# A change to a kernel

A Trainium2 kernel in raw Bass. Each change is traced through the code before it is run; then its result is given, and at the end why.

## The inputs

From the reference program:

~~~python
kernel_name = 'mk_xattn_ffn_d2_seqx_r4_552c55'
~~~

The reference program's inputs, by name, type and shape:

~~~text
x: float32 [4, 512, 256]
ctx_1024: float32 [4, 1601, 256]
mask_BxSxS2_bk1: bool [4, 512, 1601]
L0_xattn_W_kv: float32 [256, 512]
L0_xattn_b_kv: float32 [512]
L0_xattn_W_q: float32 [256, 256]
L0_xattn_b_q: float32 [256]
L0_xattn_W1: float32 [256, 1024]
L0_xattn_b1: float32 [1024]
L0_xattn_W2: float32 [1024, 256]
L0_xattn_b2: float32 [256]
L0_ffn_norm_w: float32 [256]
L0_ffn_gate_w: float32 [8, 256]
L0_ffn_gate_b: float32 [8]
L0_ffn_mlp1_w: float32 [8, 512, 256]
L0_ffn_mlp1_b: float32 [8, 512]
L0_ffn_mlp2_w: float32 [8, 256, 256]
L0_ffn_mlp2_b: float32 [8, 256]
L1_xattn_Wq: float32 [256, 1024]
L1_xattn_Wk: float32 [256, 1024]
L1_xattn_Wv: float32 [256, 1024]
L1_xattn_Wo: float32 [1024, 256]
L1_xattn_bo: float32 [256]
L1_ffn_router_w: float32 [256, 64]
L1_ffn_router_b: float32 [64]
L1_ffn_w1: float32 [64, 256, 64]
L1_ffn_b1: float32 [64, 64]
L1_ffn_w2: float32 [64, 64, 256]
L1_ffn_b2: float32 [64, 256]
L1_ffn_sw1: float32 [2, 256, 512]
L1_ffn_sb1: float32 [2, 512]
L1_ffn_sw2: float32 [2, 512, 256]
L1_ffn_sb2: float32 [2, 256]
~~~

## The kernel

This version passes the check below. Parts that the changes do not touch are left out, as marked.

~~~python
from contextlib import ExitStack
import concourse.bass as bass
from concourse import mybir
F32 = mybir.dt.float32
BF16 = mybir.dt.bfloat16
F32R = mybir.dt.float32r
U8 = mybir.dt.uint8
I32 = mybir.dt.int32
U32 = mybir.dt.uint32
ACT = mybir.ActivationFunctionType
ALU = mybir.AluOpType
AX = mybir.AxisListType
P = 128
B, S, D = 4, 512, 256
S2 = 1601
KD = D // P
QT = S // P
NT = B * QT
# ... lines 19 to 21 left out
E0, I0 = 8, 256
GR = 2
GT = NT // GR
NB = (GT * P * 2 + E0 * (P - 1)) // P
NCH = -(-NB // 4)
OWN = 14
# ... lines 28 to 40 left out
LIMIT, ALPHA = 7.0, 1.702
# ... lines 42 to 57 left out
def build_program(nc, x, ctxT, ctx, mask, cols, rows, l0_wqT, l0_wkT, l0_wv, l0_w1, l0_w2, gate_wT,
                  mlp1, mlp2, mlp1_bT, mlp2_b, l1_wp, router_w, l1_w1, l1_w2, l1_b2, out):
    with ExitStack() as ctx_all:
        def sem(name):
            return ctx_all.enter_context(nc.semaphore(name))
        def keep(name, shape, dt=F32):
            return ctx_all.enter_context(nc.sbuf_tensor(name, shape, dt))
        def arena():
            stack = ExitStack()
            def sb(name, shape, dt=F32):
                return stack.enter_context(nc.sbuf_tensor(name, shape, dt))
            return stack, sb
        X = keep("X", [P, NT, D])
        ident = keep("ident", [P, P])
        halfneg = keep("halfneg", [P, NT])
        C = keep("C", [P, NCOLS])
        R = keep("R", [P, NROWS])
# ... lines 75 to 80 stand in the diff
        mv = keep("mv", [P, NT, 2])
        ve = keep("ve", [P, NT])
        rs = keep("rs", [P, NT])
# ... lines 84 to 86 left out
        e_at = keep("e_at", [P, GR, 2, GT], I32)
        e_wk = keep("e_wk", [P, NT, 2])
        fl_a = keep("fl_a", [P, NT])
        fl_b = keep("fl_b", [P, NT])
        fl_s = keep("fl_s", [P, 2])
        PS = ctx_all.enter_context(nc.psum_tensor("PS", [P, 8, 512], F32))
# ... lines 93 to 99 left out
        stR, sb = arena()
# ... lines 101 to 106 left out
        b_d = sb("b_d", [P, NT])
        e_own = [sb(f"e_own{k}", [P, NT, E0]) for k in range(2)]
        e_c = sb("e_c", [P, 4, 4 + GT, E0])
# ... lines 110 to 116 stand in the diff
        e_col = sb("e_col", [E0, 1])
        e_thr = sb("e_thr", [E0, E0])
# ... lines 119 to 124 left out
        e_ge = sb("e_ge", [E0, NB])
        stR.close()
        stY, sb = arena()
        e_late = sb("e_late", [P, 2, QT, D])
        stY.close()
        stW, sb = arena()
# ... lines 131 to 133 left out
        stA, sb = arena()
# ... lines 135 to 155 left out
        with ExitStack() as first_use:
            a_raw = first_use.enter_context(nc.sbuf_tensor("a_raw", [P, 3, KD, D], F32))
        a_u = [sb(f"a_u{h}", [P, KD, S], F32R) for h in range(2)]
        stA.close()
        stB, sb = arena()
        memM["w1"].append([sb(f"m_w1{h}1", [P, KD, 512], F32R) for h in range(2)])
        memM["w2"].append([sb(f"m_w2{h}1", [P, 4, D], F32R) for h in range(2)])
        memM["hf"] = sb("m_hf", [P, 4, 512])
        memM["h"] = [[sb(f"m_h{h}{i}", [P, 4, 512], F32R) for h in range(2)] for i in range(2)]
        e_H = sb("e_H", [P, NT, D])
        e_w1 = sb("e_w1", [P, E0, KD, 512])
        e_w2 = sb("e_w2", [P, E0, 2, D])
# ... lines 168 to 178 stand in the diff
        stW.close()
        stD, sb = arena()
        d_w1r, d_w2r = sb("d_w1r", [P, KD, 512]), sb("d_w2r", [P, 4, D])
        d_lt = [sb("d_lt0", [E1, 512])]
        d_ts = sb("d_ts", [P, NT])
        d_rts = sb("d_rts", [P, NT])
        d_w1 = [[sb(f"d_w1{h}0", [P, KD, 512], F32R) for h in range(2)]]
        d_w2 = [[sb(f"d_w2{h}0", [P, 4, D], F32R) for h in range(2)]]
        d_w1.append([sb(f"d_w1{h}1", [P, KD, 512], F32R) for h in range(2)])
        d_w2.append([sb(f"d_w2{h}1", [P, 4, D], F32R) for h in range(2)])
# ... lines 189 to 218 left out
        stC, sb = arena()
        PG = 4
# ... lines 221 to 223 left out
        c_wo_raw = sb("c_wo_raw", [P, D])
        c_gap = sb("c_gap", [P, 256])
# ... lines 226 to 233 stand in the diff
        e_zt = [sbe(f"e_zt{i}", [P, KD, P]) for i in range(3)]
        e_h = [sbe(f"e_h{i}", [P, D]) for i in range(2)]
        e_ht = [sbe(f"e_ht{i}", [P, 2, P]) for i in range(2)]
# ... lines 237 to 239 left out
        stE.close()
# ... lines 241 to 243 left out
        c_mw = sb("c_mw", [P, NT, WIN], BF16)
        c_v.append(sb("c_v1", [P, 4, PG * P]))
# ... lines 246 to 253 left out
        stG, sb = arena()
# ... lines 255 to 262 left out
        x_done = {i: sem(f"x_done{i}") for i in (0, 1, 3)}
        LN = {k: sem("ln_" + k) for k in ("moments", "ve", "rstd", "z", "turned", "hi", "lo", "shift", "h",
                                          "zadd")}
# ... lines 266 to 268 left out
        def wait_past(eng, s, value):
            if isinstance(value, int) and value <= 0:
                return
            eng.wait_ge(s, value)
# ... lines 273 to 341 left out
        def ln_dve(dve, s, after=None, batches=range(B)):
# ... lines 343 to 349 left out
        def ln_pe(pe, s, after=None, batches=range(B)):
# ... lines 351 to 355 left out
        def ln_act(act, s, after=None, batches=range(B)):
# ... lines 357 to 693 left out
                dve.tensor_reduce(a_mx[:, i:i + 1], PS[:, 0:4, 0:CW + 1], AX.XY, ALU.max).then_inc(A["own"], 1)
# ... lines 695 to 776 left out
        def ffn_sems(tag, *own):
            return {k: sem(tag + "_" + k) for k in ("w_in", "w1_hi", "w2_hi", "w_lo", "h", "h_hi", "h_lo", "y", *own)}
        SPLIT_AT = 1
        def split_act(act, F, mem):
            def split(g, wpar):
                act.wait_ge(F["w_in"], g * 32 + 32)
                wait_past(act, F["y"], (g - 1) * B)
                act.activation(mem["w1"][wpar][0][:, :, :], mem["w1r"][:, :, :], ACT.Copy).then_inc(F["w1_hi"], 1)
            return split
        def split_pool(pool, F, mem):
            def split(g, wpar):
                pool.wait_ge(F["w_in"], g * 32 + 32)
# ... lines 789 to 800 left out
        def dense_high(act, g):
            act.wait_ge(M["w_in"], g * 32 + 32)
# ... lines 803 to 807 left out
            act.activation(memM["w1"][g][0][:, :, :], memM["w1r"][:, :, :], ACT.Copy).then_inc(M["w1_hi"], 1)
            act.activation(memM["w2"][g][0][:, :, :], memM["w2r"][:, :, :], ACT.Copy).then_inc(M["w2_hi"], 1)
        def dense_low(dve, g):
            dve.wait_ge(M["w1_hi"], g + 1)
            dve.tensor_tensor(memM["w1"][g][1][:, :, :], memM["w1r"][:, :, :], memM["w1"][g][0][:, :, :].bitcast(F32),
                              ALU.subtract).then_inc(M["w_lo"], 1)
            dve.wait_ge(M["w2_hi"], g + 1)
            dve.tensor_tensor(memM["w2"][g][1][:, :, :], memM["w2r"][:, :, :], memM["w2"][g][0][:, :, :].bitcast(F32),
                              ALU.subtract).then_inc(M["w_lo"], 1)
        def load_weights(sp, F, mem, w1, w2, g):
            sp.dma_start(mem["w1r"][:, :, :], w1[g].rearrange("(k p) n -> p k n", p=P)).then_inc(F["w_in"], 16)
            sp.dma_start(mem["w2r"][:, :, :], w2[g].rearrange("(k p) n -> p k n", p=P)).then_inc(F["w_in"], 16)
        def high_hidden(eng, F, mem, u, b, m, KTH, ready, source_unit=None):
            eng.wait_ge(ready, (u if source_unit is None else source_unit) * KTH + m + 1)
            wait_past(eng, F["y"], u - 1)
            if eng is nc.scalar:
                i = eng.activation(mem["h"][b % 2][0][:, m, :], mem["hf"][:, m, :], ACT.Copy)
# ... lines 825 to 830 left out
                              mem["h"][b % 2][0][:, m, :].bitcast(F32), ALU.subtract).then_inc(F["h_lo"], 1)
        M = ffn_sems("m", "act")
# ... lines 833 to 839 stand in the diff
        NY = 4
        PL = 16
        PLAN = [g * PL for g in range(GR)]
        def chunk_of(q):
            g, n = q // NB, q % NB
            return g * NCH + n // 4, n % 4
        def chunk_blocks(c):
            g, a = c // NCH, c % NCH * 4
            return range(g * NB + a, g * NB + min(a + 4, NB))
# ... lines 849 to 855 stand in the diff
            return {k: sem("c" + tag + k) for k in (
                "w_in", "w_hi", "w_lo", "q", "q_hi", "q_lo", "k", "k_hi", "k_lo", "v", "v_out", "s", "min", "exp", "rl",
# ... lines 858 to 888 left out
        def early_high(act, k, which, i):
# ... lines 890 to 894 left out
            act.wait_ge(M["y"], MU)
            act.activation(into[0], raw, ACT.Copy).then_inc(PF["hi"], 1)
# ... lines 897 to 903 left out
        def m_sync(sp, g):
            wait_past(sp, M["w_lo"], g * 2)
# ... lines 906 to 912 stand in the diff
            def load_biases(g):
# ... lines 914 to 919 stand in the diff
                if c >= 2:
                    sp.wait_ge(SP_["t"], chunk_blocks(c - 2)[-1] + 1)
                else:
                    sp.wait_ge(M["y"], MU)
                qs = chunk_blocks(c)
                n0 = qs[0] % NB
# ... lines 926 to 940 stand in the diff
                    for b in range(2):
                        early_mask(sp, b)
                c, n = chunk_of(q)
                if n == 0 and c + 2 < GR * NCH:
                    load_chunk(c + 2)
                sp.wait_ge(SP_["y_out"], q + 1)
                sp.dma_start(ys[q // NB][q % NB * P:(q % NB + 1) * P], e_y[q % NY][:, :]).then_inc(SP_[f"stored{q % NY}"], 16)
        def m_hidden(pe, v, tick=None):
            b, g = v // 2, v % 2
            pe.wait_ge(M["w_lo"], g * 2 + 2)
            pe.wait_ge(A["o_lo"], (b + 1) * KD)
            for m in range(4):
                if v == 0:
                    pe.wait_ge(A["t_out_dve"], NT * len(TG))
                else:
                    pe.wait_ge(M["act"], (v - 1) * 4 + m + 1)
# ... lines 957 to 959 left out
                last.then_inc(M["h"], 1)
                if tick:
                    tick(m)
        def m_gelu(act, v, ms=range(4)):
            for m in ms:
                act.wait_ge(M["h"], v * 4 + m + 1)
                wait_past(act, M["h_lo"], (v - 1) * 4 + m + 1)
                act.activation(memM["hf"][:, m, :], PS[:, m, :], ACT.Gelu, bias=col("b1", v % 2 * 4 + m)
                               ).then_inc(M["act"], 1)
        def gathered(b):
            return (GR * 2 * GT if b % 2 == 0 else 0) * 16 + (b // 2 + 1) * 8 * 16
        def combine(dve, b, of=range(2 * QT)):
            rows_of = e_rows(b)
            for j in of:
                k, i = j // QT, j % QT
# ... lines 975 to 981 stand in the diff
                dve.scalar_tensor_tensor(X[:, t, :], rows_of[:, k, i, :], e_wk[:, t, k:k + 1], X[:, t, :],
                                         ALU.mult, ALU.add).then_inc(x_done[1], 1)
            if of[-1] == 2 * QT - 1:
                dve.wait_ge(x_done[1], (b + 1) * 8)
        def gather(pool, b):
            stored_until(pool, (b // 2 + 1) * NB)
            if b == 3:
                pool.wait_ge(x_done[1], 3 * 8)
            rows_of = e_rows(b)
            for k in range(2):
                for i in range(QT):
                    at = e_at[:, b // 2, k, b % 2 * QT + i:b % 2 * QT + i + 1]
                    pool.indirect_dma_start(rows_of[:, k, i, :], None, ys[b // 2][:, :],
                                            bass.IndirectOffsetOnAxis(ap=at, axis=0)).then_inc(SP_[f"moved{b % 2}"], 16)
# ... lines 996 to 999 left out
        def mb_pe(pe):
            def m_second(v, tick):
                b, g = v // 2, v % 2
                pe.wait_ge(M["h_lo"], v * 4 + 4)
                wait_past(pe, x_done[0], b * 2)
                pe.wait_ge(A["o_lo"], B * KD)
                for i in range(QT):
# ... lines 1007 to 1013 left out
                    if i == QT - 1:
                        last.then_inc(M["y"], 1)
# ... lines 1016 to 1031 left out
            def count(g):
                pe.wait_ge(constants, TABLES)
                pe.wait_ge(SP_["planned"], PLAN[g] + 3)
                pe.matmul(PS[0:E0, 7, 0:1], e_c[:, 3, 3 + GT, :], e_ones[:, 0:1], start=True, stop=True)
                ranks = PS[:, 7, 64:64 + GT * E0]
                pe.matmul(ranks, e_tri[:, :], e_c[:, 0, 4:4 + GT, :].rearrange("p t e -> p (t e)"), start=True, stop=False,
                          skip_group_check=True)
                last = pe.matmul(ranks, e_ones[:, :], e_c[:, 3, 3:3 + GT, :].rearrange("p t e -> p (t e)"), start=False,
                                 stop=False, skip_group_check=True)
                last.then_inc(SP_["counted"], 1)
            def places(g):
                pe.wait_ge(SP_["planned"], PLAN[g] + 7)
                pe.matmul(PS[:, 7, 64:64 + GT * E0].rearrange("p (t e) -> p t e", e=E0), e_nbB[:, :],
                          e_tri[0:E0, 0:E0].unsqueeze(1).to_broadcast([E0, GT, E0]), start=False, stop=True,
                          skip_group_check=True)
                pe.matmul(PS[0:E0, 7, 1:2], e_tri[0:E0, 0:E0], e_nb[:, :], start=True, stop=True
                          ).then_inc(SP_["counted"], 1)
            def blocks_table(g):
# ... lines 1050 to 1068 stand in the diff
                    pe.matmul(PS[0:1, 6, 0:1], fl_b[:, 0:1], fl_b[:, 1:2], start=True, stop=True).then_inc(flag_sum, 1)
                for b in range(2):
# ... lines 1071 to 1089 left out
                if t == 60:
                    pe.wait_ge(SP_["planned"], PLAN[0] + PL)
# ... lines 1092 to 1102 left out
            expert = {}
            def first(q):
                g, n = q // NB, q % NB
                if n == 0:
                    pe.wait_ge(SP_["planned"], PLAN[g] + PL)
                expert[q] = pe.value_load(e_of[0:1, g, n:n + 1], min_val=0, max_val=E0 - 1)
                w = e_w1[:, bass.ds(expert[q], 1), :, :]
                if q == 0:
                    pe.wait_ge(SP_["w_in"], 2 * E0 * 16)
                pe.wait_ge(SP_["zt"], q + 1)
                pe.wait_ge(SP_["pre"], q + 1)
                for k in range(KD):
                    last = pe.matmul(PS[:, 2 + q % 2, :], e_zt[q % 3][:, k, :], w[:, 0, k, :], start=False,
                                     stop=k == KD - 1, skip_group_check=True)
                last.then_inc(SP_["h"], 1)
            def turned_back(q):
                pe.wait_ge(SP_["swiglu"], 3 * q + 3)
                wait_past(pe, SP_["ht_out"], q)
                for k in range(2):
                    last = pe.transpose(PS[:, 1, k * P:(k + 1) * P], e_h[q % 2][:, k * P:(k + 1) * P], ident[:, :])
                last.then_inc(SP_["ht"], 1)
# ... lines 1124 to 1135 stand in the diff
                    logits(3)
                if q == 2:
                    turn_logits(3)
                if q == 6:
                    count(1)
                if q == 8:
# ... lines 1142 to 1157 stand in the diff
                if 1 <= v < MU - 1:
                    m_hidden(pe, v + 1, lambda m: m_tick(8 * v + m))
# ... lines 1160 to 1168 left out
            pe.wait_ge(BR["own"], 2 * OWN + 1)
# ... lines 1170 to 1182 left out
        def mb_act(act):
            def logits_out(b):
                act.wait_ge(BR["lt"], b + 1)
                wait_past(act, BR["lg"], b)
                act.activation(b_lt[:, :], PS[0:E0, 7, :], ACT.Identity,
                               bias=col("gate_b", 0)[0:E0]).then_inc(BR["lt_out"], 1)
            def weights_of_two():
                act.wait_ge(BR["own"], (B - 1) * OWN + 6)
                for k in range(2):
                    act.activation(e_wr[:, :, k], b_d[:, :], ACT.Sigmoid, scale=1.0 - 2.0 * k).then_inc(BR["sig"], 1)
            def z_add(b, tiles=range(QT)):
                act.wait_ge(LN["shift"], b + 1)
                for i in tiles:
                    xt = X[:, b * QT + i, :]
# ... lines 1197 to 1206 stand in the diff
            def turned(q):
                act.wait_ge(SP_["t"], q + 1)
                if q >= 3:
                    act.wait_ge(SP_["h"], q - 2)
                act.activation(e_zt[q % 3][:, :, :], PS[:, 0, 0:D].rearrange("p (k t) -> p k t", k=KD), ACT.Copy
                               ).then_inc(SP_["zt"], 1)
            expert = {}
            def prefill(q):
                g, n = q // NB, q % NB
                if n == 0:
                    act.wait_ge(SP_["planned"], PLAN[g] + PL)
                    act.wait_ge(SP_["b_in"], 16 * (g + 1))
                expert[q] = act.value_load(e_of[0:1, g, n:n + 1], min_val=0, max_val=E0 - 1)
                if q >= 2:
                    act.wait_ge(SP_["swiglu"], 3 * (q - 2) + 2)
                else:
                    act.wait_ge(M["act"], MU * 4)
                act.activation(PS[:, 2 + q % 2, :], expert_biases(g)[:, bass.ds(expert[q], 1), :].squeeze(1), ACT.Copy
                               ).then_inc(SP_["pre"], 1)
            def gate(q):
                act.wait_ge(SP_["swiglu"], 3 * q + 1)
                act.activation(e_gs[:, :], e_hf[:, 0:D], ACT.Silu, scale=ALPHA).then_inc(SP_["sig"], 1)
            def out_of(q):
# ... lines 1230 to 1241 stand in the diff
                if q == 4:
                    z_add(3, (2, 3))
                if q == 5:
                    weights_of_two()
                for b in range(2):
                    if q == (38, 44)[b]:
                        for j in range(2):
                            ln_high(act, 2, b, j, 6 + j)
# ... lines 1250 to 1256 stand in the diff
                high(b)
                z_add(b)
# ... lines 1259 to 1261 left out
            act.wait_ge(M["h_hi"], 7 * 4)
            for m in range(4):
                m_gelu(act, 7, (m,))
                if m:
                    high_hidden(act, M, memM, 7, 7, m - 1, 4, M["act"])
            high_hidden(act, M, memM, 7, 7, 3, 4, M["act"])
# ... lines 1268 to 1275 left out
            prefill(2)
            high(3)
# ... lines 1278 to 1283 stand in the diff
                early_tick(q)
                if q + 2 < GR * NB:
                    gate(q + 2)
# ... lines 1287 to 1292 stand in the diff
            pool.memset(e_ones[:, :], 1.0).then_inc(constants, 1)
            pool.iota(e_iota[:, :], [[1, 24]], base=0, channel_multiplier=0).then_inc(constants, 1)
# ... lines 1295 to 1302 left out
            pool.tensor_scalar(e_thr[:, :], e_n[0:E0, 0:E0], float(P), None, ALU.mult).then_inc(constants, 1)
        def scatter(pool, g, order):
            pool.wait_ge(SP_["planned"], PLAN[g] + 11)
# ... lines 1306 to 1309 left out
        def mb_pool(pool):
# ... lines 1311 to 1334 left out
            pool.wait_ge(SP_["moved0"], GR * 2 * GT * 16)
# ... lines 1336 to 1343 left out
        def mb_dve(dve):
            def m_add(b):
                dve.wait_ge(M["y"], 2 * b + 2)
                dve.wait_ge(bias_added, B)
                for h in range(2):
                    xs = X[:, b * QT + 2 * h:b * QT + 2 * h + 2, :]
# ... lines 1350 to 1380 left out
            def two_greatest(b):
                o, bt = b * OWN, slice(b * QT, (b + 1) * QT)
# ... lines 1383 to 1390 left out
                dve.tensor_tensor(b_d[:, bt], b_top[:, :, 0], b_top[:, :, 1], ALU.subtract).then_inc(BR["own"], 1)
# ... lines 1392 to 1396 left out
                dve.tensor_copy(b_if[:, :, :], b_ix[:, :, 0:2]).then_inc(BR["own"], 1)
            def ownership(b):
                o, bt = b * OWN + 3 + 2 * QT, slice(b * QT, (b + 1) * QT)
                dve.wait_ge(BR["own"], o)
                for k in range(2):
                    dve.tensor_tensor(e_own[k][:, bt, :], e_n[:, 0:E0].unsqueeze(1).to_broadcast([P, QT, E0]),
                                      b_if[:, :, k:k + 1].to_broadcast([P, QT, E0]), ALU.is_equal).then_inc(BR["own"], 1)
                dve.wait_ge(BR["own"], o + 2)
                dve.tensor_tensor(e_c[:, 0, 4 + b % 2 * QT:4 + (b % 2 + 1) * QT, :], e_own[0][:, bt, :], e_own[1][:, bt, :],
                                  ALU.add).then_inc(BR["own"], 1)
            def running_counts(g):
                s = PLAN[g]
                dve.wait_ge(BR["own"], (2 * g + 2) * OWN)
                for n in range(3):
                    if n:
                        dve.wait_ge(SP_["planned"], s + n)
                    dve.tensor_tensor(e_c[:, n + 1, 4:4 + GT, :], e_c[:, n, 4:4 + GT, :],
                                      e_c[:, n, 4 - (1 << n):4 - (1 << n) + GT, :], ALU.add).then_inc(SP_["planned"], 1)
            def block_counts(g):
                s = PLAN[g] + 3
                dve.wait_ge(SP_["counted"], 3 * g + 1)
                dve.tensor_copy(e_cnt[:, :], PS[0:E0, 7, 0:1]).then_inc(SP_["planned"], 1)
                dve.wait_ge(SP_["planned"], s + 1)
                dve.tensor_scalar(e_cmp[:, :], e_thr[:, :], e_cnt[:, 0:1], None, ALU.is_lt).then_inc(SP_["planned"], 1)
                dve.wait_ge(SP_["planned"], s + 2)
                dve.tensor_reduce(e_nb[:, :], e_cmp[:, :], AX.X, ALU.add).then_inc(SP_["planned"], 1)
                dve.wait_ge(SP_["planned"], s + 3)
                dve.tensor_scalar(e_nbB[:, :], e_ones[0:E0, :], e_nb[:, 0:1], float(P), ALU.mult, ALU.mult
                                  ).then_inc(SP_["planned"], 1)
            def slots(g):
# ... lines 1427 to 1429 left out
                for k in range(2):
                    dve.tensor_tensor(e_sel[:, k, :, :], pos, e_own[k][:, g * GT:(g + 1) * GT, :], ALU.mult
                                      ).then_inc(SP_["planned"], 1)
                dve.wait_ge(SP_["planned"], s + 2)
                dve.tensor_reduce(e_pf[:, :, :], e_sel[:, :, :, :], AX.X, ALU.add).then_inc(SP_["planned"], 1)
                dve.wait_ge(SP_["planned"], s + 3)
                dve.tensor_copy(e_at[:, g, :, :], e_pf[:, :, :]).then_inc(SP_["planned"], 1)
            def owners(g):
                s = PLAN[g] + 11
                dve.tensor_copy(e_cs[:, :], PS[0:E0, 7, 1:2]).then_inc(SP_["planned"], 1)
                dve.wait_ge(SP_["planned"], s + 1)
                dve.tensor_tensor(e_ce[:, :], e_cs[:, :], e_nb[:, :], ALU.add).then_inc(SP_["planned"], 1)
                dve.wait_ge(SP_["planned"], s + 2)
                dve.tensor_scalar(e_ge[:, :], e_n[0:E0, 0:NB], e_ce[:, 0:1], None, ALU.is_ge).then_inc(SP_["planned"], 1)
                dve.wait_ge(SP_["planned"], s + 3)
                dve.scalar_tensor_tensor(e_hot[:, g, :], e_n[0:E0, 0:NB], e_cs[:, 0:1], e_ge[:, :], ALU.is_ge,
                                         ALU.subtract).then_inc(SP_["planned"], 1)
            def table(g):
                dve.wait_ge(SP_["counted"], 3 * g + 3)
# ... lines 1449 to 1470 stand in the diff
                    dve.tensor_scalar(e_hf[:, j * D:(j + 1) * D], PS[:, 2 + q % 2, j * D:(j + 1) * D], float(j), LIMIT + j,
                                      ALU.add, ALU.min).then_inc(SP_["swiglu"], 1)
# ... lines 1473 to 1476 left out
                dve.scalar_tensor_tensor(e_h[q % 2][:, :], e_hf[:, D:2 * D], 1.0 - LIMIT, e_gs[:, :],
                                         ALU.max, ALU.mult).then_inc(SP_["swiglu"], 1)
# ... lines 1479 to 1485 left out
            def tick(q):
# ... lines 1487 to 1506 left out
                    table(1)
# ... lines 1508 to 1515 stand in the diff
                if q == 32:
# ... lines 1517 to 1595 left out
        DR = {k: BR[k] for k in ("w_in", "w_hi", "w_lo", "lt", "lt_out", "lg", "wt", "wt_out")}
# ... lines 1597 to 1599 left out
        def d_first_sync(sp):
            sp.dma_start(memD["w1r"][:, :, :], l1_w1[0].rearrange("(k p) n -> p k n", p=P)).then_inc(DM["w_in"], 16)
            sp.dma_start(memD["w2r"][:, :, :], l1_w2[0].rearrange("(k p) n -> p k n", p=P)).then_inc(DM["w_in"], 16)
        def d_first_pool(pool):
            pool.wait_ge(DM["w_in"], 32)
# ... lines 1605 to 1612 left out
        def d_sync(sp):
            sp.dma_start(d_rw_raw[:, :, :], router_w.rearrange("(k p) e -> p k e", p=P)).then_inc(DR["w_in"], 16)
            sp.dma_start(d_b2[:, :], l1_b2).then_inc(DR["w_in"], 16)
            def weights(g):
                sp.wait_ge(DM["w_lo"], g * 2)
                sp.dma_start(memD["w1r"][:, :, :], l1_w1[g].rearrange("(k p) n -> p k n", p=P)).then_inc(DM["w_in"], 16)
                sp.dma_start(memD["w2r"][:, :, :], l1_w2[g].rearrange("(k p) n -> p k n", p=P)).then_inc(DM["w_in"], 16)
            def by_token(g, b, r):
                wait_past(sp, DM["mul"], (r - 1) * 4)
                for s in range(2):
                    src = wscratch[(g - GS) * 8:(g - GS) * 8 + 8, b * S:(b + 1) * S].rearrange("(m s) t -> s m t", s=2)[s]
                    sp.dma_start(d_wb[b % 2][s * H1:(s + 1) * H1, :, :],
                                 src.unsqueeze(0).to_broadcast([H1, 4, S])).then_inc(DM[f"wb_in{b % 2}"], 16)
# ... lines 1626 to 1632 stand in the diff
                sp.wait_ge(DR[f"stored{b % 2}"], 16 * (b // 2 + 1))
                by_token(GS, b, b)
# ... lines 1635 to 1641 left out
        def d_pe(pe):
# ... lines 1643 to 1654 left out
            def second(u):
                g, b = u // B, u % B
                pe.wait_ge(DM["h_lo"], u * 4 + 4)
# ... lines 1658 to 1664 stand in the diff
                    for k in range(4):
                        last = split_matmul(pe, o, [h[:, k, i * P:(i + 1) * P] for h in memD["h"][b % 2]],
# ... lines 1667 to 1670 left out
            def logits(b):
                if b == 0:
                    pe.wait_ge(LN["lo"], 2 * B * 4)
                    pe.wait_ge(DR["w_lo"], 2)
                    pe.wait_ge(DR["w_in"], 64)
# ... lines 1676 to 1681 left out
            def turn_logits(b):
                pe.wait_ge(DR["lt_out"], B + b + 1)
                wait_past(pe, DR["exp"], b * QT)
                for i in range(QT):
                    last = pe.transpose(d_turned(b)[:, i * E1:(i + 1) * E1], d_lt[b % 2][:, i * P:(i + 1) * P],
                                        ident[0:E1, 0:E1])
                last.then_inc(DR["lg"], 1)
# ... lines 1689 to 1695 stand in the diff
            hidden(0)
            for u in range(DU):
# ... lines 1698 to 1709 left out
        def d_act(act):
# ... lines 1711 to 1718 left out
            def exponentials(b):
                act.wait_ge(DR["max"], b + 1)
                for i in range(QT):
                    n = b * QT + i
# ... lines 1723 to 1729 stand in the diff
                for m in range(4):
                    act.wait_ge(DM["h"], u * 4 + m + 1)
# ... lines 1732 to 1734 left out
                if u == 0:
                    act.wait_ge(DR["w_in"], 64)
                    act.activation(d_rw[0][:, :, :], d_rw_raw[:, :, :], ACT.Copy).then_inc(DR["w_hi"], 1)
# ... lines 1738 to 1760 left out
        def d_dve(dve):
            split = split_dve(dve, DM, memD)
            def greatest(b):
                dve.wait_ge(DR["lg"], B + b + 1)
                dve.tensor_reduce(d_nm[:, b * QT:(b + 1) * QT], d_turned(b).rearrange("p (i e) -> p i e", e=E1),
                                  AX.X, ALU.max, negate=True).then_inc(DR["max"], 1)
            def weights(b):
# ... lines 1768 to 1772 left out
                for i in range(QT):
                    n = b * QT + i
                    dve.tensor_scalar(d_pr[:, n, :], d_pr[:, n, :], d_rsm[:, n:n + 1], None,
                                      ALU.mult).then_inc(DR["own"], 1)
# ... lines 1777 to 1780 left out
                dve.tensor_reduce(d_ts[:, ts], d_top[:, ts, :], AX.X, ALU.add).then_inc(DR["own"], 1)
                for i in range(QT):
                    n = b * QT + i
                    dve.match_replace(d_mr[:, i, :], d_top[:, n, :], d_pr[:, n, :], -1.0).then_inc(DR["own"], 1)
# ... lines 1785 to 1791 stand in the diff
                for i in range(QT):
                    n = b * QT + i
                    dve.tensor_scalar(d_w[:, b % 2, i, :], d_w[:, b % 2, i, :], d_rts[:, n:n + 1], None, ALU.mult).then_inc(DR["w"], 1)
            def add_second(u):
                b = u % B
                dve.wait_ge(DM["y"], u + 1)
                for h in range(2):
                    xs = X[:, b * QT + 2 * h:b * QT + 2 * h + 2, :]
                    dve.tensor_tensor(xs, PS[:, 4 + h, :].rearrange("p (t d) -> p t d", t=2), xs,
                                      ALU.add).then_inc(x_done[3], 1)
            for u in range(DU):
                g, b = u // B, u % B
                r = u - GS * B
                if g >= GS:
                    dve.wait_ge(DM[f"wb_in{b % 2}"], (r // 2 + 1) * 32)
                    for m in range(4):
                        dve.wait_ge(DM["act"], u * 4 + m + 1)
                        dve.tensor_tensor(memD["hf"][:, m, :], memD["hf"][:, m, :], d_wb[b % 2][:, m, :],
                                          ALU.mult).then_inc(DM["mul"], 1)
# ... lines 1811 to 1832 left out
        def add_bo(pool, b):
            pool.wait_ge(LN["z"], (2 * B + b + 1) * QT)
            pool.tensor_tensor(X[:, b * QT:(b + 1) * QT, :], X[:, b * QT:(b + 1) * QT, :],
                               row("bo").unsqueeze(1).to_broadcast([P, QT, D]), ALU.add).then_inc(bo_added, 1)
# ... lines 1837 to 1845 left out
        def c_sync(sp, m, F, fast=False):
# ... lines 1847 to 1983 left out
        def c_act(act, m, F, fast=False):
# ... lines 1985 to 1992 left out
            def unit(it, b):
# ... lines 1994 to 2017 left out
                for n in range(8):
# ... lines 2019 to 2024 left out
                    act.activation(m["pr"][n % np_][:, :], m["sm"][n % 2][:, :], ACT.Exp, bias=m["mn"][:, n:n + 1],
                                   scale=-1.0, accum_out=m["l"][:, n:n + 1]).then_inc(F["exp"], 1)
# ... lines 2027 to 2050 left out
        def c_dve(dve, m, F, fast=False):
# ... lines 2052 to 2062 left out
            def unit(it, b):
# ... lines 2064 to 2135 left out
                for h in range(2):
                    xs = X[:, b * QT + 2 * h:b * QT + 2 * h + 2, :] if fast else X[:, bass.ds(b * QT + 2 * h, 2), :]
# ... lines 2138 to 2216 left out
        def w_pe(pe, F):
# ... lines 2218 to 2290 left out
            def project(u):
# ... lines 2292 to 2296 left out
                for i in range(QT):
                    o = PS[:, BY + i // 2, (i % 2) * D:(i % 2 + 1) * D]
                    for n, (a, c) in enumerate([(0, 0), (0, 1), (1, 0)]):
                        last = pe.matmul(o, c_u[a][:, i * P:(i + 1) * P], c_wo[p][c][:, :],
                                         start=p == 0 and i % 2 == 0 and n == 0, stop=p == PG - 1 and n == 2,
                                         skip_group_check=True)
# ... lines 2303 to 2335 left out
        def w_act(act, F):
# ... lines 2337 to 2358 left out
            def exponentials(s):
                for h in range(2):
                    act.wait_ge(F["min"], 2 * s + h + 1)
                    wait_past(act, F["t"], 2 * (s - 3) + h + 1)
                    act.activation(c_pr[s % 3][h][:, :], c_sm[h][:, :], ACT.Exp, bias=c_mn[:, s % 4, h:h + 1],
                                   scale=-1.0, accum_out=c_l[:, s % 4, h:h + 1]).then_inc(F["exp"], 1)
# ... lines 2365 to 2430 left out
        def w_dve(dve, F):
# ... lines 2432 to 2472 left out
            def add(ph):
# ... lines 2474 to 2476 left out
                for h in range(2):
                    xs = X[:, b * QT + 2 * h:b * QT + 2 * h + 2, :]
# ... lines 2479 to 2663 left out
~~~

## The check

Each version is built for the chip and then run in the instruction-level simulator with its race detector on. The run must end, and the outputs must be finite and agree with the reference within bounds. A version can fail by a data race, a semaphore race, a deadlock, NaN or inf, wrong values, a read of memory that it has not written, or a refusal by the build. The simulator fills memory that was never written with NaN and refuses most reads of bytes that still belong to an earlier tile.

## Change 1, to the kernel above

~~~diff
--- before.py
+++ after.py
@@ -75,6 +75,10 @@
         stT, sb = arena()
         ZT = sb("ZT", [P, B, 2, KD, S], F32R)
         stT.close()
+        stU, sb = arena()
+        sb("e_b1early", [P, E0, D])
+        e_b2late = sb("e_b2late", [P, E0, D])
+        stU.close()
         e_bb = keep("e_bb", [P, GR * E0, 2 * D])
         Z = keep("Z", [P, QT, D])
         st = keep("st", [P, NT, 6])
@@ -110,7 +114,6 @@
         e_ac = sb("e_ac", [P, B, 2, QT])
         e_sel = sb("e_sel", [P, 2, GT, E0])
         e_pf = sb("e_pf", [P, 2, GT])
-        e_s1 = sb("e_s1", [P, 2, QT, E0])
         e_iota = sb("e_iota", [P, 24], I32)
         e_n = sb("e_n", [P, 24])
         e_icol = sb("e_icol", [E0, 1], I32)
@@ -168,11 +171,8 @@
         b_gate_raw = sb("b_gate_raw", [P, KD, E0])
         b_gate = [sb(f"b_gate{h}", [P, KD, E0], F32R) for h in range(2)]
         b_lt = sb("b_lt", [E0, 512])
-        b_s2 = sb("b_s2", [P, NT, E0])
         e_y2 = [sb(f"e_y{i}", [P, D]) for i in (2, 3)]
         e_wr = sb("e_wr", [P, NT, 2])
-        b_wT = b_lt
-        b_b2 = sb("b_b2", [E0, D])
         e_hot = sb("e_hot", [E0, GR, NB])
         e_of = sb("e_of", [1, GR, 24], I32)
         stB.close()
@@ -226,8 +226,12 @@
         c_cr = sb("c_cr", [P, KD, WIN])
         c_wv = [sb(f"c_wv{h}", [P, KD, PG * P], F32R) for h in range(2)]
         c_c = [[sb(f"c_c{h}{i}", [P, KD, WIN], F32R) for h in range(2)] for i in range(2)]
-        c_qk = [[sb(f"c_qk{h}{i}", [P, 2 * KD, P], F32R) for h in range(2)] for i in range(PG)]
-        c_wo = [[sb(f"c_wo{h}{i}", [P, D], F32R) for h in range(2)] for i in range(PG)]
+        c_qk = [[sb(f"c_qk{h}{i}", [P, 2 * KD, P], F32R) for h in range(2)] for i in range(PG - 1)]
+        c_wo = [[sb(f"c_wo{h}{i}", [P, D], F32R) for h in range(2)] for i in range(PG - 2)]
+        with ExitStack() as first_use:
+            e_b2 = [first_use.enter_context(nc.sbuf_tensor("e_b2", [P, E0, D], F32)), e_b2late]
+        c_qk.append([sb(f"c_qk{h}{PG - 1}", [P, 2 * KD, P], F32R) for h in range(2)])
+        c_wo += [[sb(f"c_wo{h}{i}", [P, D], F32R) for h in range(2)] for i in (PG - 2, PG - 1)]
         c_mu = [sb(f"c_mu{i}", [P, QT, WIN], U8) for i in range(2)]
         stE, sbe = arena()
         e_z = [sbe(f"e_z{i}", [P, 4, D]) for i in range(2)]
@@ -833,7 +837,7 @@
         bias_added = sem("m_bias_added")
         MU = 2 * B
         BR = {k: sem("br_" + k) for k in ("w_in", "w_hi", "w_lo", "lt", "lt_out", "lg", "own", "sig", "wt",
-                                          "wt_out", "yb", "x")}
+                                          "wt_out", "pre")}
         SP_ = {k: sem("e_" + k) for k in ("w_in", "counted", "planned", "moved0", "moved1", "z_in0", "z_in1",
                                           "b_in", "pre", "t", "zt", "h", "swiglu", "sig", "ht", "ht_out", "y", "y_out",
                                           "stored0", "stored1", "stored2", "stored3")}
@@ -849,7 +853,7 @@
         def stored_until(eng, q):
             for i in range(NY):
                 eng.wait_ge(SP_[f"stored{i}"], 16 * len(range(i, q, NY)))
-        BIAS_AT = [13, 16, 19, 22]
+        B2_LATE = NB + 6
         def expert_biases(g):
             return e_bb[:, g * E0:(g + 1) * E0, :]
         def attn_sems(tag):
@@ -906,7 +910,6 @@
             load_weights(sp, M, memM, l0_w1, l0_w2, g)
         def b_sync(sp):
             sp.dma_start(b_gate_raw[:, :, :], gate_wT.rearrange("(k p) e -> p k e", p=P)).then_inc(BR["w_in"], 16)
-            sp.dma_start(b_b2[:, :], mlp2_b).then_inc(BR["w_in"], 16)
             for e in range(E0):
                 sp.dma_start(e_w1[:, e, :, :], mlp1[e].rearrange("(k p) n -> p k n", p=P)).then_inc(SP_["w_in"], 16)
                 sp.dma_start(e_w2[:, e, :, :], mlp2[e].rearrange("(k p) n -> p k n", p=P)).then_inc(SP_["w_in"], 16)
@@ -914,6 +917,9 @@
                 sp.wait_ge(BR["lt"], 2 * g + 2)
                 sp.dma_start(expert_biases(g), mlp1_bT.partition_broadcast(P)).then_inc(SP_["b_in"], 16)
             load_biases(0)
+            def load_output_biases(g):
+                sp.dma_start(e_b2[g][:, :, :], mlp2_b.partition_broadcast(P)).then_inc(*((BR["w_in"], 16) if g == 0 else
+                                                                                         (SP_["b_in"], 16)))
             def load_chunk(c):
                 if c % NCH == 0:
                     sp.wait_ge(SP_["moved0"], (c // NCH + 1) * 2 * GT * 16)
@@ -926,15 +932,19 @@
                 sp.dma_start(e_z[c % 2][:, 0:len(qs), :],
                              zs[c // NCH][n0 * P:(n0 + len(qs)) * P].rearrange("(n p) d -> p n d", p=P)
                              ).then_inc(SP_[f"z_in{c % 2}"], 16)
+            sp.wait_ge(M["y"], MU)
+            load_output_biases(0)
             load_chunk(0)
             load_chunk(1)
             for q in range(GR * NB):
                 for k, which, i in early_in(q + 1):
                     if k == 0:
-                        sp.wait_ge(BR["own"], B * OWN + 4 * B)
+                        sp.wait_ge(BR["own"], B * OWN + B)
                     early_load(sp, k)
                 if q == 4:
                     load_biases(1)
+                if q == NB + 2:
+                    load_output_biases(1)
                 if q == 14:
                     sp.wait_ge(LN["lo"], 2 * B * 2)
                     sp.wait_ge(LN["zadd"], B)
@@ -975,7 +985,6 @@
                 if j == 0:
                     dve.wait_ge(SP_[f"moved{b % 2}"], gathered(b))
                     dve.wait_ge(LN["zadd"], b + 1)
-                    dve.wait_ge(BR["x"], 2 * b + 2)
                 if j == QT:
                     dve.wait_ge(x_done[1], b * 8 + QT)
                 t = b * QT + i
@@ -1050,19 +1059,6 @@
                 pe.wait_ge(SP_["planned"], PLAN[g] + 15)
                 last = pe.matmul(PS[0:1, 7, 128:128 + NB], e_col[:, :], e_hot[:, g, :], start=True, stop=True)
                 last.then_inc(SP_["counted"], 1)
-            def turn_weights(b):
-                pe.wait_ge(BR["own"], B * OWN + 4 * (b + 1))
-                wait_past(pe, BR["x"], b * 2)
-                for i in range(QT):
-                    last = pe.transpose(PS[0:E0, 6, i * P:(i + 1) * P], b_s2[:, b * QT + i, :], ident[:, :])
-                last.then_inc(BR["wt"], 1)
-            def biases(b):
-                pe.wait_ge(BR["wt_out"], b + 1)
-                pe.wait_ge(BR["w_in"], 32)
-                for i in range(QT):
-                    last = pe.matmul(PS[:, 6 + i // 2, (i % 2) * D:(i % 2 + 1) * D], b_wT[:, i * P:(i + 1) * P],
-                                     b_b2[:, :], start=True, stop=True)
-                last.then_inc(BR["yb"], 1)
             def m_tick(t):
                 if t == 8:
                     pe.wait_ge(flag_sum, 7)
@@ -1124,12 +1120,10 @@
             def second(q):
                 w = e_w2[:, bass.ds(expert[q], 1), :, :]
                 pe.wait_ge(SP_["ht_out"], q + 1)
-                if q >= 2:
-                    pe.wait_ge(SP_["y_out"], q - 1)
-                else:
-                    pe.wait_ge(x_done[0], 2 * B)
+                pe.wait_ge(BR["pre"], q + 1)
                 for k in range(KD):
-                    last = pe.matmul(PS[:, 4 + q % 2, 0:D], e_ht[q % 2][:, k, :], w[:, 0, k, :], start=k == 0, stop=k == KD - 1)
+                    last = pe.matmul(PS[:, 4 + q % 2, 0:D], e_ht[q % 2][:, k, :], w[:, 0, k, :], start=False,
+                                     stop=k == KD - 1, skip_group_check=True)
                 last.then_inc(SP_["y"], 1)
             def tick(q):
                 if q == 1:
@@ -1142,16 +1136,9 @@
                     places(1)
                 if q == 11:
                     blocks_table(1)
-                for b in range(B):
-                    if q == BIAS_AT[b]:
-                        if b == 0:
-                            pe.wait_ge(SP_["planned"], PLAN[1] + PL)
-                        turn_weights(b)
-                    if q == BIAS_AT[b] + 1:
-                        biases(b)
                 for b in range(2):
                     if q == (37, 43)[b]:
-                        pe.wait_ge(BR["x"], 2 * B)
+                        pe.wait_ge(SP_["planned"], PLAN[1] + PL)
                         for j in range(2):
                             ln_turn(pe, 2, b, j, 6 + j)
             for v in range(MU):
@@ -1197,10 +1184,6 @@
                     one = act.activation(xt, xt, ACT.Identity, scale=e_ac[:, b, 0, i:i + 1], bias=e_ac[:, b, 1, i:i + 1])
                     if i == QT - 1:
                         one.then_inc(LN["zadd"], 1)
-            def weights_out(b):
-                act.wait_ge(BR["wt"], b + 1)
-                wait_past(act, BR["yb"], b)
-                act.activation(b_wT[:, :], PS[0:E0, 6, :], ACT.Copy).then_inc(BR["wt_out"], 1)
             def high(b):
                 for j in range(2):
                     ln_high(act, 1, b, j, 6 + j)
@@ -1230,12 +1213,21 @@
                 act.wait_ge(SP_["y"], q + 1)
                 wait_past(act, SP_[f"stored{q % NY}"], 16 * (q // NY))
                 act.activation(e_y[q % NY][:, :], PS[:, 4 + q % 2, 0:D], ACT.Copy).then_inc(SP_["y_out"], 1)
+            def prefill_output(q):
+                late = q >= B2_LATE
+                if q == 0:
+                    act.wait_ge(BR["w_in"], 32)
+                if q == B2_LATE:
+                    act.wait_ge(SP_["b_in"], 16 * (GR + 1))
+                if q < 2:
+                    act.wait_ge(x_done[0], 2 * B)
+                else:
+                    act.wait_ge(SP_["y_out"], q - 1)
+                act.activation(PS[:, 4 + q % 2, 0:D], e_b2[late][:, bass.ds(expert[q], 1), :].squeeze(1), ACT.Copy, scale=ALPHA
+                               ).then_inc(BR["pre"], 1)
             def early_tick(q):
                 if q == 2:
                     logits_out(3)
-                for b in range(B):
-                    if q == BIAS_AT[b] + 1:
-                        weights_out(b)
             def tick(q):
                 if q == 3:
                     z_add(3, (0, 1))
@@ -1250,7 +1242,7 @@
                 for k, which, i in early_in(q):
                     early_high(act, k, which, i)
             m_gelu(act, 2)
-            act.wait_ge(BR["w_in"], 32)
+            act.wait_ge(BR["w_in"], 16)
             act.activation(b_gate[0][:, :, :], b_gate_raw[:, :, :], ACT.Copy).then_inc(BR["w_hi"], 1)
             for b in range(2):
                 m_gelu(act, 2 * b + 3)
@@ -1278,6 +1270,8 @@
             turned(2)
             gate(1)
             prefill(3)
+            prefill_output(0)
+            prefill_output(1)
             for q in range(GR * NB):
                 if q + 3 < GR * NB:
                     turned(q + 3)
@@ -1287,6 +1281,8 @@
                 if q + 4 < GR * NB:
                     prefill(q + 4)
                 out_of(q)
+                if q + 2 < GR * NB:
+                    prefill_output(q + 2)
                 tick(q)
         def tables(pool):
             pool.wait_ge(M["w_lo"], 4)
@@ -1449,22 +1445,9 @@
                 dve.tensor_copy(e_of[:, g, 0:NB], PS[0:1, 7, 128:128 + NB]).then_inc(SP_["planned"], 1)
             def routed(b):
                 bt = slice(b * QT, (b + 1) * QT)
-                o = B * OWN + 4 * b
                 dve.wait_ge(BR["sig"], 2)
                 dve.tensor_scalar(e_wk[:, bt, :], e_wr[:, bt, :], 1.0 / ALPHA, None, ALU.mult).then_inc(BR["own"], 1)
-                for k in range(2):
-                    dve.tensor_tensor(e_s1[:, k, :, :], e_own[k][:, bt, :],
-                                      e_wr[:, bt, k:k + 1].to_broadcast([P, QT, E0]), ALU.mult).then_inc(BR["own"], 1)
-                dve.wait_ge(BR["own"], o + 3)
-                dve.tensor_tensor(b_s2[:, bt, :], e_s1[:, 0, :, :], e_s1[:, 1, :, :], ALU.add).then_inc(BR["own"], 1)
-                dve.wait_ge(BR["own"], o + 4)
-            def add_biases(b):
-                dve.wait_ge(BR["yb"], b + 1)
-                dve.wait_ge(LN["zadd"], b + 1)
-                for h in range(2):
-                    xs = X[:, b * QT + 2 * h:b * QT + 2 * h + 2, :]
-                    dve.tensor_tensor(xs, PS[:, 6 + h, :].rearrange("p (t d) -> p t d", t=2), xs,
-                                      ALU.add).then_inc(BR["x"], 1)
+                dve.wait_ge(BR["own"], B * OWN + b + 1)
             def swiglu(q):
                 dve.wait_ge(SP_["h"], q + 1)
                 for j in range(2):
@@ -1508,8 +1491,6 @@
                 for b in range(B):
                     if q == (11, 12, 13, 14)[b]:
                         routed(b)
-                    if q == BIAS_AT[b] + 2:
-                        add_biases(b)
                 for k, part in enumerate([(0, 0, 2), (0, 2, 4), (0, 4, 6), (0, 6, 8)]):
                     if q == 28 + k:
                         combine(dve, 0, range(*part[1:]))
@@ -1626,7 +1607,7 @@
             weights(1)
             weights(2)
             for b in range(B):
-                sp.wait_ge(DR["wt_out"], (B + b) + 1)
+                sp.wait_ge(DR["wt_out"], b + 1)
                 sp.dma_start(wscratch[0:E1, b * S:(b + 1) * S], d_wT[b][0:E1, :]).then_inc(DR[f"stored{b % 2}"], 16)
                 if b == 1:
                     weights(GS + 1)
@@ -1658,7 +1639,7 @@
                 wait_past(pe, x_done[3], u * 2)
                 if g == GD - 1:
                     pe.wait_ge(DR["one"], B)
-                    pe.wait_ge(DR["wt_out"], B + b + 1)
+                    pe.wait_ge(DR["wt_out"], b + 1)
                     pe.wait_ge(DR["w_in"], 64)
                 for i in range(QT):
                     o = PS[:, 4 + i // 2, (i % 2) * D:(i % 2 + 1) * D]
@@ -1689,7 +1670,7 @@
             def turn_weights(b):
                 pe.wait_ge(DR["w"], b * QT + QT)
                 pe.wait_ge(DR["lt_out"], 2 * B)
-                wait_past(pe, DR["wt_out"], B + b if b else 0)
+                wait_past(pe, DR["wt_out"], b)
                 for i in range(QT):
                     last = pe.transpose(PS[0:E1, 6, i * P:(i + 1) * P], d_w[:, b % 2, i, :], ident[:, :])
                 last.then_inc(DR["wt"], 1)
@@ -1723,7 +1704,7 @@
                     act.activation(d_pr[:, n, :], d_turned(b)[:, i * E1:(i + 1) * E1], ACT.Exp,
                                    bias=d_nm[:, n:n + 1], accum_out=d_sm[:, n:n + 1]).then_inc(DR["exp"], 1)
             def weights_out(b):
-                act.wait_ge(DR["wt"], B + b + 1)
+                act.wait_ge(DR["wt"], b + 1)
                 act.activation(d_wT[b][0:E1, :], PS[0:E1, 6, :], ACT.Copy).then_inc(DR["wt_out"], 1)
             for u in range(DU):
                 g, b = u // B, u % B
@@ -1785,7 +1766,7 @@
                 dve.wait_ge(DR["own"], own + 2 * QT + 2)
                 dve.reciprocal(d_rts[:, ts], d_ts[:, ts]).then_inc(DR["own"], 1)
                 dve.wait_ge(DR["own"], own + 3 * QT + 3)
-                wait_past(dve, DR["wt"], B + b - 1 if b >= 2 else 0)
+                wait_past(dve, DR["wt"], b - 1)
                 dve.scalar_tensor_tensor(d_w[:, b % 2, :, :], d_mr[:, :, :], -1.0, d_pr[:, ts, :], ALU.is_equal,
                                          ALU.mult).then_inc(DR["sel"], 1)
                 dve.wait_ge(DR["sel"], b + 1)
~~~

### Trace

1. Hunks in order.
- `stU` lays `e_b1early` and `e_b2late` at the base later given to `e_bb`.
- `e_s1`, `b_s2`, `b_wT` and `b_b2` go.
- `c_qk` and `c_wo` are split round a first-use tensor `e_b2[0]`.
- `BR` loses "yb" and "x" and gains "pre". `BIAS_AT` becomes `B2_LATE`.
- SP drops the `b_b2` load and adds `load_output_biases(0/1)`. The early-load wait becomes `B * OWN + B`.
- `combine` drops its "x" wait. PE drops `turn_weights(b)`/`biases` of the expert layer.
- `second` becomes `start=False` over banks 4 and 5. The wait at q 37/43 becomes `PLAN[1] + PL`.
- ACT gains `prefill_output` and loses `weights_out`. The gate wait becomes 16.
- DVE's `routed` shrinks and `add_biases` goes.
- Layer 1's "wt"/"wt_out" offsets lose `B`.

2. Constants: GT = 8, NB = (2048 + 1016) // 128 = 23, 46 blocks in all, `B2_LATE` = 29. The block result holds ALPHA * (h @ W2), because `gate` uses Silu with `scale=ALPHA`, and `e_wk` is `e_wr` / ALPHA. Prefill writes ALPHA * b2, so the combine gives w * (h @ W2 + b2). The arithmetic agrees with the removed path.

3. Does `e_b2late` sit on live bytes? One [P,8,256] fp32 tensor is 8 KiB. `e_b2late` takes bytes 8–16 KiB from that base. `e_bb` is 16 * 512 * 4 = 32 KiB, group 0 its first 16 KiB, so experts 4–7 of group 0 are overwritten. The load is issued at SP q = 25, after `SP_["y_out"]` >= 25. ACT runs `prefill(q + 4)` before `out_of(q)`, so prefill(28) precedes out_of(24), and group 0's last prefill (22) is older. No reader of group 0 remains.

4. The same bytes are ZT batch 1, since ZT is 8 KiB per batch. The expert layer's logits of batches 0 and 1 are finished by `BR["lt"]` >= 2, waited for at `load_biases(0)`. The next visible writer is `ln_high(act, 2, b, j, 6 + j)` at q = 44, for b = 1. `prefill_output(45)`, the last read, is issued in loop q = 43. Both are ACT instructions, and the Trainium skill's PSUM page gives ScalarE a strict FIFO queue. The slot is free in time.

5. Does `e_b2[0]` fit? `c_qk` at index 3 is 2 * 2 KiB and `c_wo` at 2 and 3 is 4 * 1 KiB: 8 KiB, equal to `e_b2`. `c_mu` and `e_z` therefore keep their addresses. The load follows `sp.wait_ge(M["y"], MU)`, the wait that `load_chunk` also has for `e_z`, so dense-layer tensors underneath have been consumed. Its last read is prefill_output(28), in loop q = 26. Early writers of `c_qk[..][3]` and `c_wo[2..3]` go through `early_in`, whose lines are left out; nothing printed puts one before q = 26.

6. Semaphore `BR["w_in"]`: 16 from the gate, 32 from `e_b2[0]`, 48 and 64 from `d_rw_raw` and `d_b2`. Can the second DMA help to meet ACT's wait for 16? Its issue needs `M["y"]` = 8, which needs ACT's later `m_gelu(act, 7, ...)`, issued behind that wait. So only the gate's DMA can meet it. `prefill_output(0)` waits for 32, and layer 1's wait for 64 keeps its sum.

7. Semaphore `SP_["b_in"]`: 16, 32, then 48 from `load_output_biases(1)`. `prefill(23)` waits for 32 in loop q = 19, long before SP reaches q = 25. `prefill_output(29)` waits for 48 in loop q = 27; SP needed only y_out 25, already given. No cycle arises, and no ambiguity.

8. Is the prefill accumulated or overwritten? The Trainium skill's PSUM page says a matmul without `first_mm` adds only where the written bit is set, and ScalarE does not change the bits. The question is the state of banks 4 and 5 at q = 0 and 1. `m_add(b)` waits `M["y"]` for `2 * b + 2` and adds once per half, while `M["y"]` counts one per (b, g). So the dense output accumulates over g = 0 and g = 1 in PSUM, with two tile halves per bank. A `first_mm` on the second half of g = 0 would clear the first half's bits and make g = 1 overwrite it, so the passing flags must start a bank once and leave both halves set. Columns 0:256 thus carry set bits, and later `start=False` matmuls clear none.

9. Order on banks 4 and 5. q = 0, 1: ACT waits `x_done[0]` >= 8, after DVE's last dense read. q >= 2: it waits `y_out` >= q - 1, meaning out_of(q - 2) has read the bank. PE waits `BR["pre"]` >= q + 1 and DVE no longer touches these banks. With q = 2: out_of(0), prefill_output(2) on bank 4, while PE works in bank 5. No collision follows.

10. Could ACT block? It issues `high(3)` before prefill_output(0); layer norm of batch 3 already needs the dense add of batch 3, so `x_done[0]` = 8 is reachable. In loop q, out_of(q) needs second(q), which needs pre q + 1 from loop q - 2. The last trip, q = 43, prefills 45; trips 44 and 45 skip. `expert[q + 2]` has been loaded by `prefill` by then.

11. `routed` counts: 56 before it, one per batch after, ending at 60; SP's `B * OWN + B` = 60 agrees, as does the internal wait 56 + b + 1. `combine(0)` at q = 28 follows all four calls on DVE, and `LN["zadd"]` still orders it behind ACT's writes of X.

12. Removed waits. At q = 37 PE writes banks 6 and 7; the new wait for 32 covers DVE's `table(1)` read of bank 7, and the expert layer's `turn_weights`, `weights_out`, `biases` and `add_biases`, which used bank 6, are deleted. Layer 1: PE turn b waits `wt_out` b, ACT waits `wt` b + 1, DVE's reuse of `d_w[b % 2]` waits `wt` b - 1, SP and `second` wait `wt_out` b + 1. With B fewer increments each value matches.

13. Small shifts: `e_hot`, `e_of` and `e_y2` move down but stay above `e_w2`; routing tables move 256 bytes within their arena. New operands are legal: ACT reads SBUF, writes fp32 PSUM, with an immediate scale on Copy. The broadcast source [8,256] matches [P,8,256].

14. The riskiest access is the overwrite of `e_b2[0]` by early weights, where the schedule is unprinted, then the bit state at q = 0, closed by the accumulation over g. No printed line yields a failure, so the forecast is a pass.

Verdict before the run: it passes the check (chance of passing: 77 in 100).

### Result

The version failed with a data race.

~~~text
RaceCondition: Single-core race (core 0)
WRITE(ZT) without proper synchronization with prior op READ(e_b2late) which is Activation instruction #506, but this WRITE is only synchronized with Activation instructions through #505.
Prior Instruction I-3838 : ACT Activation out=[dt.float32@PS_set+2560:[[4096, 128], [1, 256]]] in=[dt.float32@e_b2late_set:R[Activation_tmp_3836][[2048, 128], [1, 256]], 0, 1.702, 0] func=ActivationFunctionType.Copy  update:S[br_pre]++1
Current Instruction I-3843 : ACT Activation wait:S[ln_turned]>=19 out=[dt.float32r@ZT_set+2048:[[8192, 128], [512, 2], [1, 256]]] in=[dt.float32@PS_set+3072:[[4096, 128], [1, 512]], 0, 1, 0] func=ActivationFunctionType.Copy  update:S[ln_hi]++1
~~~

## Trying a fix

`ZT_set+2048` is batch 1 of ZT (2 * 2 * 512 elements per batch), the bytes of `e_b2late`. I-3838 writes bank 5 and raises `br_pre`: `prefill_output(45)`, issued in trip 43 just after `out_of(43)`. I-3843 is `ln_high(act, 2, 1, 0, 6)` of trip 44. Its own wait, `ln_turned` 19, covers neither that read nor its increment. The wait of `prefill_output(45)` for `y_out` 44 covers `out_of(43)`, which is #505. Step 4 of the trace took ACT's queue order as enough, but the check asks for a counted completion. The added `e_b2late` set this off. A repair must make ACT wait for all 46 `BR["pre"]` increments before the batch 1 writes. One wait ahead of the `j` loop serves both writes; batch 0 lies outside `e_b2late`.

~~~diff
--- before.py
+++ after.py
@@ -1238,4 +1238,6 @@
                 for b in range(2):
                     if q == (38, 44)[b]:
+                        if b == 1:
+                            act.wait_ge(BR["pre"], GR * NB)
                         for j in range(2):
                             ln_high(act, 2, b, j, 6 + j)
~~~

The 46th `BR["pre"]` increment belongs to the named read, and all 46 are issued before trip 44, so the wait orders both batch 1 writes and cannot block on later work. No count or address changes. What remains is what the stop at trip 44 may have hidden: layer 1 tensors over the shifted `e_y2`, `e_wr`, `e_hot` and `e_of`, and its lowered `wt` counts, partly in left-out lines. A pass is more likely than not. Chance of passing: 77 in 100.

The patched version passed the check.

The pass confirms that one counted wait closes the reported pair, and that nothing in layer 1 was hidden behind it; the patched version was not run on a chip. The patch cures the fault under the check's rule and gives up only ACT's freedom to start the batch 1 writes before `prefill_output(45)` completes. "A repair must make ACT wait for all 46 `BR["pre"]` increments" is too strong: `second(45)` waits for the 46th, so a wait for `SP_["y"]` 46 would also order the pair, though whether ACT could meet it at that point of trip 44 rests partly on left-out lines.

## Why change 1 failed

The rule that decides is the check's own: an earlier activation on ScalarE counts as done for a later one that touches its bytes only through a semaphore wait or an explicit drain. In trip 44, `out_of(44)` waits for `SP_["y"]` 45, and `second(44)` needed `BR["pre"]` 45 only.

The `ln_high` lines stood before the change. Those bytes then held `e_bb` group 0, last read by `prefill(22)`, long since confirmed.

Chip harm is unclear: ScalarE's queue is strict FIFO and `out_of(44)` lies between, but a ScalarE write following a read without a wait was not run there.

The trace in hindsight. Step 4 went wrong. It named the very pair and closed it with "Both are ACT instructions, and the Trainium skill's PSUM page gives ScalarE a strict FIFO queue. The slot is free in time." That takes queue order for completion, while the check's race detector asks for a semaphore wait or an explicit drain between these two instructions.

The printed code showed the gap: `pe.wait_ge(BR["pre"], q + 1)` in `second` gives 45 for q = 44, one short of the 46 prefills. Step 14 inherits the error: its "No printed line yields a failure" is false, and neither the `e_b2[0]` overwrite nor the bit state was the place that failed. The patched version passes with both left as they were. The counts of steps 2, 6, 7 and 11 hold.

To carry over. When a change lays a new buffer on bytes that a later compute instruction of the same engine rewrites, find the semaphore wait or explicit drain before that write which proves the last read complete, counting to the final trip; queue order alone does not satisfy this race detector.
